# A change to a kernel

A Trainium2 kernel in Tile for eight cores. Each change is traced through the code before it is run; then its result is given, and at the end why.

## The inputs

From the reference program:

~~~python
kernel_name = 'mk_conv_preact_d4_conv_nchw256_r4_dbd8c4'
~~~

The reference program's inputs, by name, type and shape, before any split over the cores:

~~~text
x: bfloat16 [8, 64, 56, 56]
L0_conv_w1: bfloat16 [12, 64]
L0_conv_b1: bfloat16 [12]
L0_conv_w2: bfloat16 [576, 12]
L0_conv_b2: bfloat16 [576]
L0_conv_ws: bfloat16 [9, 64]
L0_conv_bs: bfloat16 [9]
L0_conv_fn_std: bfloat16 [576]
L1_conv_Wq: bfloat16 [8, 64]
L1_conv_bq: bfloat16 [8]
L1_conv_Wk: bfloat16 [8, 64]
L1_conv_bk: bfloat16 [8]
L1_conv_Wv: bfloat16 [64, 64]
L1_conv_bv: bfloat16 [64]
L2_conv_weight: bfloat16 [64, 64, 3, 3]
L2_conv_bias: bfloat16 [64]
L3_conv_q_w: bfloat16 [16, 64]
L3_conv_k_w: bfloat16 [16, 64]
L3_conv_v_w: bfloat16 [64, 64]
~~~

## The kernel

This version passes the check below.

~~~python
from contextlib import ExitStack
from concourse import bass, mybir
BF = mybir.dt.bfloat16
F32 = mybir.dt.float32
ALU = mybir.AluOpType
ACT = mybir.ActivationFunctionType
AX = mybir.AxisListType
C = 64
HH = 56
NT = HH * HH
NH = NT // 2
CH = 4
CW = 7 * HH
def input_shard_spec():
    return {"x": (("core_a", "core_b", "hbm"), None, None, None)}
def kernel(tc, ins, outs):
    nc = tc.nc
    V, S, G, T, SY = nc.vector, nc.scalar, nc.gpsimd, nc.tensor, nc.sync
    out = outs[0]
    x = ins["x"]
    with ExitStack() as st:
        ET = mybir.EngineType
        st.enter_context(tc.manual_schedule(engines={ET.DVE, ET.PE, ET.Activation, ET.Pool, ET.SP}))
        cp = st.enter_context(tc.sbuf_pool(name="const", bufs=1))
        wk = st.enter_context(tc.sbuf_pool(name="work", bufs=1))
        ap_ = st.enter_context(tc.sbuf_pool(name="attn", bufs=3))
        pre = ExitStack()
        ep = pre.enter_context(tc.sbuf_pool(name="early", bufs=1))
        zp = pre.enter_context(tc.sbuf_pool(name="zp", bufs=4))
        pp = pre.enter_context(tc.psum_pool(name="pp", bufs=4))
        psum = {"f": lambda dt=F32, w=512: pp.tile([128, w], dt, name="pt", tag="pt")}
        psum["d"] = None
        def acc():
            return pp.tile([128, 512], F32, name="acc", tag="acc")
        def sm(dt=F32, w=512):
            return psum["f"](dt, w)
        def ct(shape, dt, name):
            return cp.tile(shape, dt, name=name)
        xr = ep.tile([128, 57, HH], BF, name="xr")
        xf = x.rearrange("b c h w -> (b c) h w")
        SY.dma_start(out=xr[0:64, 1:29, :], in_=xf[:, 0:28, :])
        S.dma_start(out=xr[64:128, 0:28, :], in_=xf[:, 0:28, :])
        SY.dma_start(out=xr[0:64, 29:57, :], in_=xf[:, 28:56, :])
        S.dma_start(out=xr[64:128, 28:56, :], in_=xf[:, 28:56, :])
        ones128 = ct([128, 128], BF, "ones128")
        V.memset(ones128[:], 1.0)
        ident = ct([128, 128], BF, "ident")
        G.affine_select(out=ident[:], in_=ones128[:], pattern=[[-1, 128]], compare_op=ALU.is_equal,
                        fill=0.0, base=0, channel_multiplier=1)
        junk = ct([1, 4], F32, "junk")
        S.activation(out=junk[:, 0:1], in_=ones128[0:1, 0:1], func=ACT.Sqrt)
        ws_n = ct([9, C], BF, "ws_n")
        bs_n = ct([9, 1], BF, "bs_n")
        w1_n = ct([12, 2, C], BF, "w1_n")
        w2_n = ct([C, 9, 12], BF, "w2_n")
        b1_t = ct([12, 1], BF, "b1_t")
        b2_t = ct([128, 9], BF, "b2_t")
        fn_t = ct([128, 9], BF, "fn_t")
        G.dma_start(out=ws_n[:], in_=ins["L0_conv_ws"][:, :])
        G.dma_start(out=bs_n[:], in_=ins["L0_conv_bs"].rearrange("(k o) -> k o", o=1))
        S.dma_start(out=w2_n[:], in_=ins["L0_conv_w2"].rearrange("(c k) m -> c k m", k=9))
        SY.dma_start(out=w1_n[:], in_=ins["L0_conv_w1"][:, :].unsqueeze(1).broadcast_to([12, 2, C]))
        SY.dma_start(out=b1_t[:], in_=ins["L0_conv_b1"].rearrange("(k o) -> k o", o=1))
        for nm, t in (("L0_conv_b2", b2_t), ("L0_conv_fn_std", fn_t)):
            src = ins[nm].rearrange("(c k) -> c k", k=9)
            G.dma_start(out=t[0:64, :], in_=src)
            G.dma_start(out=t[64:128, :], in_=src)
        wc_n = ct([C, C, 9], BF, "wc_n")
        S.dma_start(out=wc_n[:], in_=ins["L2_conv_weight"].rearrange("o i u v -> o i (u v)"))
        wq1_n = ct([8, 2, C], BF, "wq1_n")
        wk1_n = ct([8, 2, C], BF, "wk1_n")
        bq1_t = ct([8, 1], BF, "bq1_t")
        bk1_t = ct([8, 1], BF, "bk1_t")
        wv1_n = ct([C, 2, C], BF, "wv1_n")
        bv1_t = ct([128, 1], BF, "bv1_t")
        b2c_t = ct([128, 1], BF, "b2c_t")
        wq_n = ct([16, 2, C], BF, "wq_n")
        wk_n = ct([16, 2, C], BF, "wk_n")
        wv_n = ct([C, 2, C], BF, "wv_n")
        SY.dma_start(out=wk1_n[:], in_=ins["L1_conv_Wk"][:, :].unsqueeze(1).broadcast_to([8, 2, C]))
        SY.dma_start(out=bq1_t[:], in_=ins["L1_conv_bq"].rearrange("(k o) -> k o", o=1))
        SY.dma_start(out=wv1_n[:], in_=ins["L1_conv_Wv"][:, :].unsqueeze(1).broadcast_to([C, 2, C]))
        SY.dma_start(out=wq1_n[:], in_=ins["L1_conv_Wq"][:, :].unsqueeze(1).broadcast_to([8, 2, C]))
        SY.dma_start(out=bk1_t[:], in_=ins["L1_conv_bk"].rearrange("(k o) -> k o", o=1))
        for h in range(2):
            SY.dma_start(out=bv1_t[64 * h:64 * h + 64, :], in_=ins["L1_conv_bv"].rearrange("(k o) -> k o", o=1))
            SY.dma_start(out=b2c_t[64 * h:64 * h + 64, :], in_=ins["L2_conv_bias"].rearrange("(k o) -> k o", o=1))
        SY.dma_start(out=wq_n[:], in_=ins["L3_conv_q_w"][:, :].unsqueeze(1).broadcast_to([16, 2, C]))
        SY.dma_start(out=wk_n[:], in_=ins["L3_conv_k_w"][:, :].unsqueeze(1).broadcast_to([16, 2, C]))
        SY.dma_start(out=wv_n[:], in_=ins["L3_conv_v_w"][:, :].unsqueeze(1).broadcast_to([C, 2, C]))
        V.memset(xr[0:64, 0:1, :], 0.0)
        V.memset(xr[64:128, 56:57, :], 0.0)
        bmask = ct([128, 128], BF, "bmask")
        V.memset(bmask[:], 0.0)
        V.memset(bmask[0:64, 0:64], 1.0)
        V.memset(bmask[64:128, 64:128], 1.0)
        ones1 = ct([1, 128], F32, "ones1")
        V.memset(ones1[:], 1.0)
        nhalf = ct([128, 1], F32, "nhalf")
        V.memset(nhalf[:], -0.5)
        er = ct([1, 2], F32, "er")
        V.memset(er[:, 0:1], 0.0)
        V.memset(er[:, 1:2], 1e-5)
        wst2 = ct([128, 2, 9], BF, "wst2")
        V.memset(wst2[:], 0.0)
        swid = ct([128, 128], BF, "swid")
        V.tensor_copy(out=swid[:, 0:64], in_=ident[:, 64:128])
        V.tensor_copy(out=swid[:, 64:128], in_=ident[:, 0:64])
        gm = ct([128, 128], F32, "gm")
        tA = ct([128, 128], BF, "tA")
        V.tensor_tensor(out=tA[:], in0=ident[:], in1=swid[:], op=ALU.add)
        tAv = tA[:].rearrange("p (n t) -> p n t", t=2)
        gmv = gm[:].rearrange("p (n t) -> p n t", t=2)
        V.tensor_tensor(out=tAv[:, :, 0], in0=tAv[:, :, 0], in1=tAv[:, :, 1], op=ALU.add)
        V.tensor_scalar(out=gmv, in0=tAv[:, :, 0].unsqueeze(2).broadcast_to([128, 64, 2]), scalar1=0.25,
                        scalar2=None, op0=ALU.mult)
        cm = ct([9, 9], F32, "cm")
        V.tensor_scalar(out=cm[:], in0=ident[0:9, 0:9], scalar1=-1.0 / 9.0, scalar2=None, op0=ALU.add)
        ones512 = ct([128, 512], BF, "ones512")
        G.memset(ones512[:], 1.0)
        def fill(n):
            if n:
                p = sm() if psum["d"] is None else psum["d"]
                for _ in range(n):
                    T.matmul(out=p[:], lhsT=ones128[:], rhs=ones512[:], start=True, stop=True)
        ws_f = ct([9, 2, C], F32, "ws_f")
        V.tensor_copy(out=ws_f[:], in_=ws_n[:].unsqueeze(1).broadcast_to([9, 2, C]))
        bs_f = ct([9, 1], F32, "bs_f")
        V.tensor_copy(out=bs_f[:], in_=bs_n[:])
        pw = sm()
        T.matmul(out=pw[:, 0:9], lhsT=ws_f[:].rearrange("k t c -> k (t c)"), rhs=cm[:], start=True, stop=True)
        T.matmul(out=pw[0:1, 16:25], lhsT=bs_f[:], rhs=cm[:], start=True, stop=True)
        for h in range(2):
            r = slice(64 * h, 64 * h + 64)
            V.tensor_copy(out=wst2[r, h, :], in_=pw[r, 0:9])
        bsr = ct([1, 26, 9], BF, "bsr")
        bsr2 = ct([1, 26, 9], BF, "bsr2")
        bsc = ct([1, 9], F32, "bsc")
        V.tensor_copy(out=bsc[:], in_=pw[0:1, 16:25])
        V.tensor_copy(out=bsr[:], in_=bsc[:].unsqueeze(1).broadcast_to([1, 26, 9]))
        V.tensor_tensor(out=bsr2[:], in0=bsc[:].unsqueeze(1).broadcast_to([1, 26, 9]), in1=bsr[:], op=ALU.subtract)
        tp = ep.tile([128, 57, HH + 2], BF, name="tp")
        t0 = ep.tile([128, 57, HH], BF, name="t0")
        G.memset(tp[:, :, 0:1], 0.0)
        G.memset(tp[:, :, HH + 1:HH + 2], 0.0)
        EK = ct([128, 9, 2, C], BF, "EK")
        G.memset(EK[:], 0.0)
        snc = ep.tile([128, NH], BF, name="snc")
        G.memset(snc[:], 0.0)
        G.tensor_copy(out=EK[0:18], in_=ident[0:18, 0:18].rearrange("p (h k) -> p k h", h=2).unsqueeze(3)
                      .broadcast_to([18, 9, 2, C]))
        p1 = sm(BF, 1024)
        T.transpose(out=p1[:, 0:12], in_=w1_n[:].rearrange("k t c -> k (t c)"), identity=ident[0:12, 0:12])
        w1T = ct([128, 12], BF, "w1T")
        S.activation(out=w1T[:], in_=p1[:, 0:12], func=ACT.Copy, scale=0.5)
        w2T = ct([12, 9, 2, C], BF, "w2T")
        p2 = sm(BF, 1024)
        for k in range(9):
            T.transpose(out=p2[0:12, 64 * k:64 * k + 64], in_=w2_n[:, k, :], identity=ident[0:64, 0:64])
        for h in range(2):
            S.activation(out=w2T[:, :, h, :], in_=p2[0:12, 0:576].rearrange("m (k c) -> m k c", k=9), func=ACT.Copy)
        def gn_stats(stats, tag, fills, mid=None):
            fill(fills[0])
            pg = sm()
            T.matmul(out=pg[:, 0:2], lhsT=ones1[:], rhs=er[:], start=True, stop=False)
            mv = wk.tile([128, 2], F32, name="mv" + tag)
            V.bn_aggr(out=mv[:], in_=stats[:].rearrange("p a b -> p (a b)"))
            V.scalar_tensor_tensor(out=mv[:, 1:2], in0=mv[:, 0:1], scalar=mv[:, 0:1], in1=mv[:, 1:2],
                                   op0=ALU.mult, op1=ALU.add)
            T.matmul(out=pg[:, 0:2], lhsT=gm[:], rhs=mv[:], start=False, stop=True)
            fill(fills[1])
            g2 = wk.tile([128, 2], F32, name="g2" + tag)
            V.tensor_copy(out=g2[:], in_=pg[:, 0:2])
            var = wk.tile([128, 1], F32, name="var" + tag)
            V.scalar_tensor_tensor(out=var[:], in0=g2[:, 0:1], scalar=g2[:, 0:1], in1=g2[:, 1:2],
                                   op0=ALU.mult, op1=ALU.subtract, reverse1=True)
            V.tensor_scalar(out=var[:], in0=var[:], scalar1=1e-5, scalar2=None, op0=ALU.max)
            a = wk.tile([128, 1], F32, name="a" + tag)
            G.tensor_tensor(out=a[:], in0=var[:], in1=nhalf[:], op=ALU.pow)
            if mid is not None:
                mid()
            return g2[:, 0:1], a, mv
        def norm(eng, dst, src, m, a, r=slice(0, 128)):
            eng.tensor_scalar(out=dst, in0=src, scalar1=m[r], scalar2=a[r, 0:1], op0=ALU.subtract, op1=ALU.mult)
        def mean_norm(m, a, mv, tag):
            mn = wk.tile([128, 1], BF, name="mn" + tag)
            V.tensor_scalar(out=mn[:], in0=mv[:, 0:1], scalar1=m, scalar2=a[:, 0:1], op0=ALU.subtract, op1=ALU.mult)
            return mn
        wct = wc_n[:].rearrange("o i k -> o k i")
        wneg = ct([C, 9, C], BF, "wneg")
        wtern = ct([C, 9, 2, C], BF, "wtern")
        def tern_a():
            V.tensor_scalar(out=wneg[:], in0=wct, scalar1=-0.05, scalar2=-1.0, op0=ALU.is_lt, op1=ALU.mult)
        def tern_b():
            V.scalar_tensor_tensor(out=wtern[:, :, 0, :], in0=wct, scalar=0.05, in1=wneg[:], op0=ALU.is_gt, op1=ALU.add)
        xa = xr[:, 1:57:2, :]
        st0 = wk.tile([128, CH, 6], F32, name="st0")
        for ch in range(CH):
            V.bn_stats(out=st0[:, ch, :], in_=xa[:, 7 * ch:7 * ch + 7, :])
        m0, a0, mv0 = gn_stats(st0, "0", (4, 5), tern_a)
        b0 = wk.tile([128, 1], F32, name="b0")
        V.scalar_tensor_tensor(out=b0[:], in0=m0, scalar=-1.0, in1=a0[:], op0=ALU.mult, op1=ALU.mult)
        x0a = ep.tile([128, 28, HH], BF, name="x0a")
        norm(V, x0a[:], xa, m0, a0)
        x0f = x0a[:].rearrange("p a b -> p (a b)")
        mn0 = mean_norm(m0, a0, mv0, "0")
        S.activation(out=tp[:, 0:29, 1:HH + 1], in_=xr[:, 0:29, :], func=ACT.Identity, scale=a0[:, 0:1], bias=b0[:, 0:1])
        G.tensor_scalar(out=t0[:], in0=xr[:], scalar1=a0[:, 0:1], scalar2=b0[:, 0:1], op0=ALU.mult, op1=ALU.add)
        pst = acc()
        T.matmul(out=pst[:, 0:234], lhsT=ones128[0:1, :], rhs=bsr[:].rearrange("p t k -> p (t k)"), start=True, stop=False)
        for t in range(13):
            n = min(128, NH - 128 * t)
            T.matmul(out=pst[0:n, 18 * t:18 * t + 18], lhsT=x0f[:, 128 * t:128 * t + n],
                     rhs=wst2[:].rearrange("p h k -> p (h k)"), start=False, stop=False)
        T.matmul(out=pst[:, 0:234], lhsT=ones128[0:1, :], rhs=bsr2[:].rearrange("p t k -> p (t k)"), start=False, stop=True)
        pm = acc()
        T.matmul(out=pm[0:12, 0:1], lhsT=w1T[:], rhs=mn0[:], start=True, stop=True)
        norm(V, tp[:, 29:57, 1:HH + 1], xr[:, 29:57, :], m0, a0)
        g0 = float(2.0 ** 0.5 / 3.0)
        sT = ep.tile([128, 26, 9], F32, name="sT")
        S.activation(out=sT[:], in_=pst[:, 0:234].rearrange("p (t k) -> p t k", k=9), func=ACT.Square)
        y1 = wk.tile([12, 1], BF, name="y1")
        V.tensor_scalar(out=y1[:], in0=pm[0:12, 0:1], scalar1=b1_t[:, 0:1], scalar2=0.0, op0=ALU.add, op1=ALU.max)
        fill(3)
        py = acc()
        for k in range(9):
            T.matmul(out=py[:, k:k + 1], lhsT=w2T[:, k].rearrange("m t c -> m (t c)"), rhs=y1[:], start=True, stop=True)
        ssq = wk.tile([128, 26], F32, name="ssq")
        V.tensor_reduce(out=ssq[:], in_=sT[:], axis=AX.X, op=ALU.add)
        S.activation(out=ssq[:], in_=ssq[:], func=ACT.Sqrt, scale=0.125 / (g0 * g0))
        y2 = wk.tile([128, 9], F32, name="y2")
        V.tensor_tensor(out=y2[:], in0=py[:, 0:9], in1=b2_t[:], op=ALU.add)
        yst = wk.tile([128, 6], F32, name="yst")
        V.bn_stats(out=yst[:], in_=y2[:])
        V.tensor_scalar(out=ssq[:], in0=ssq[:], scalar1=1e-10 / g0, scalar2=None, op0=ALU.add)
        V.reciprocal(out=ssq[:], in_=ssq[:])
        sn = ep.tile([128, 13, 18], BF, name="sn")
        V.tensor_tensor(out=sn[:].rearrange("p t (h k) -> p (t h) k", h=2),
                        in0=pst[:, 0:234].rearrange("p (t k) -> p t k", k=9),
                        in1=ssq[:].unsqueeze(2).broadcast_to([128, 26, 9]), op=ALU.mult)
        ymv = wk.tile([128, 2], F32, name="ymv")
        V.bn_aggr(out=ymv[:], in_=yst[:])
        ysd = wk.tile([128, 1], F32, name="ysd")
        V.tensor_scalar(out=ysd[:], in0=ymv[:, 1:2], scalar1=9.0 / 8.0, scalar2=0.0, op0=ALU.mult, op1=ALU.max)
        S.activation(out=ysd[:], in_=ysd[:], func=ACT.Sqrt)
        fill(7)
        prs = []
        for q in range(4):
            n0, n1 = 4 * q, min(13, 4 * q + 4)
            pr = sm()
            prs.append(pr)
            for t in range(n0, n1):
                n = min(128, NH - 128 * t)
                T.matmul(out=pr[0:18, 128 * (t - n0):128 * (t - n0) + n], lhsT=sn[0:n, t, :],
                         rhs=ident[0:n, 0:n], start=True, stop=True)
            w = min(NH, 512 * (q + 1)) - 512 * q
            if q % 2 == 0:
                S.activation(out=snc[0:18, 512 * q:512 * q + w], in_=pr[0:18, 0:w], func=ACT.Copy)
            else:
                V.tensor_copy(out=snc[0:18, 512 * q:512 * q + w], in_=pr[0:18, 0:w])
        G.memset(t0[0:64, 0:1, :], 0.0)
        G.memset(t0[64:128, 56:57, :], 0.0)
        G.memset(tp[0:64, 0:1, :], 0.0)
        G.memset(tp[64:128, 56:57, :], 0.0)
        DT = [1, 4, 7, 6]
        AT = [0, 2, 3, 5, 8]
        sbc = ep.tile([128, 4, NH], BF, name="sbc")
        zd = ep.tile([128, 4, 28, HH], BF, name="zd")
        for i, k in enumerate(DT):
            for h in range(2):
                SY.dma_start(out=sbc[64 * h:64 * h + 64, i, :],
                             in_=snc[9 * h + k:9 * h + k + 1, :].unsqueeze(1).broadcast_to([1, 64, NH]))
        V.tensor_scalar(out=ysd[:], in0=ysd[:], scalar1=1e-10, scalar2=None, op0=ALU.add)
        V.reciprocal(out=ysd[:], in_=ysd[:])
        V.tensor_scalar(out=y2[:], in0=y2[:], scalar1=ymv[:, 0:1], scalar2=ysd[:, 0:1], op0=ALU.subtract, op1=ALU.mult)
        cf = wk.tile([128, 9], BF, name="cf")
        V.tensor_tensor(out=cf[:], in0=y2[:], in1=fn_t[:], op=ALU.mult)
        DG = ep.tile([128, 9, 128], BF, name="DG")
        V.tensor_tensor(out=DG[:], in0=swid[:].unsqueeze(1).broadcast_to([128, 9, 128]),
                        in1=cf[:].unsqueeze(2).broadcast_to([128, 9, 128]), op=ALU.mult)
        def tapsrc(k, j0, nj):
            dy, dx = divmod(k, 3)
            r0 = 2 * j0 + dy
            if dx == 1:
                return t0[:, r0:r0 + 2 * nj - 1:2, :]
            return tp[:, r0:r0 + 2 * nj - 1:2, dx:dx + HH]
        x1 = wk.tile([128, 28, HH], BF, name="x1")
        st1 = wk.tile([128, CH, 6], F32, name="st1")
        x1f = x1[:].rearrange("p a b -> p (a b)")
        po1 = []
        for ch in range(CH):
            po = acc()
            po1.append(po)
            T.matmul(out=po[:, 0:CW], lhsT=swid[:], rhs=xa[:, 7 * ch:7 * ch + 7, :], start=True, stop=False)
        zz = {}
        def bcast(ch):
            for i, k in enumerate(AT):
                pb = sm()
                T.matmul(out=pb[:, 0:CW], lhsT=EK[:, k].rearrange("p h c -> p (h c)"), rhs=snc[:, CW * ch:CW * ch + CW],
                         start=True, stop=True)
                s_ = zp.tile([128, 7, HH], BF, name="ssb", tag="ssb", bufs=8)
                S.activation(out=s_[:], in_=pb[:, 0:CW].rearrange("p (a b) -> p a b", a=7), func=ACT.Copy)
                z = zp.tile([128, 7, HH], BF, name="z", tag="z", bufs=20)
                eng = G if i < 2 else V
                eng.tensor_tensor(out=z[:], in0=s_[:], in1=tapsrc(k, 7 * ch, 7), op=ALU.mult)
                zz[ch, i] = z
        def accum(ch):
            for i in (2, 3, 4, 0, 1):
                T.matmul(out=po1[ch][:, 0:CW], lhsT=DG[:, AT[i], :], rhs=zz[ch, i][:], start=False, stop=False)
        def dtap(i):
            V.tensor_tensor(out=zd[:, i], in0=sbc[:, i].rearrange("p (a b) -> p a b", b=HH), in1=tapsrc(DT[i], 0, 28),
                            op=ALU.mult)
        def daccum(i):
            for ch in range(CH):
                T.matmul(out=po1[ch][:, 0:CW], lhsT=DG[:, DT[i], :], rhs=zd[:, i, 7 * ch:7 * ch + 7, :],
                         start=False, stop=False)
        def fin(ch):
            V.tensor_tensor(out=zd[:, 3, 7 * ch:7 * ch + 7, :],
                            in0=sbc[:, 3, CW * ch:CW * ch + CW].rearrange("p (a b) -> p a b", b=HH),
                            in1=tapsrc(DT[3], 7 * ch, 7), op=ALU.mult)
            T.matmul(out=po1[ch][:, 0:CW], lhsT=DG[:, DT[3], :], rhs=zd[:, 3, 7 * ch:7 * ch + 7, :],
                     start=False, stop=True)
        def stat(ch):
            V.bn_stats(out=st1[:, ch, :], in_=po1[ch][:, 0:CW])
            S.activation(out=x1f[:, CW * ch:CW * ch + CW], in_=po1[ch][:, 0:CW], func=ACT.Copy)
        bcast(0)
        dtap(0)
        bcast(1)
        accum(0)
        daccum(0)
        dtap(1)
        bcast(2)
        accum(1)
        daccum(1)
        dtap(2)
        bcast(3)
        accum(2)
        daccum(2)
        fin(0)
        fin(1)
        fin(2)
        stat(0)
        stat(1)
        accum(3)
        fin(3)
        stat(2)
        stat(3)
        wk1T = ct([128, 8], BF, "wk1T")
        bqb = ct([8, 128], BF, "bqb")
        WV1 = ct([128, 128], BF, "WV1")
        bv1f = ct([128, 1], F32, "bv1f")
        b2cf = ct([128, 1], F32, "b2cf")
        G.memset(WV1[:], 0.0)
        G.tensor_scalar(out=bqb[:], in0=ones128[0:8, :], scalar1=bq1_t[:, 0:1], scalar2=None, op0=ALU.mult)
        G.tensor_copy(out=bv1f[:], in_=bv1_t[:])
        G.tensor_copy(out=b2cf[:], in_=b2c_t[:])
        p3 = sm(BF, 1024)
        T.transpose(out=p3[:, 0:8], in_=wk1_n[:].rearrange("k t c -> k (t c)"), identity=ident[0:8, 0:8])
        T.transpose(out=p3[:, 64:128], in_=wv1_n[:].rearrange("k t c -> k (t c)"), identity=ident[0:64, 0:64])
        S.activation(out=wk1T[:], in_=p3[:, 0:8], func=ACT.Copy, scale=0.5)
        for h in range(2):
            r = slice(64 * h, 64 * h + 64)
            S.activation(out=WV1[r, r], in_=p3[r, 64:128], func=ACT.Copy)
        S.activation(out=junk[:, 1:2], in_=x1f[0:1, NH - 1:NH], func=ACT.Sigmoid)
        m1, a1, mv1 = gn_stats(st1, "1", (3, 8), tern_b)
        xn1 = ep.tile([128, NH], BF, name="xn1")
        norm(V, xn1[:, 0:CW], x1f[:, 0:CW], m1, a1)
        mn1 = mean_norm(m1, a1, mv1, "1")
        norm(V, xn1[:, CW:2 * CW], x1f[:, CW:2 * CW], m1, a1)
        norm(V, xn1[:, 2 * CW:], x1f[:, 2 * CW:], m1, a1)
        vv = []
        for ch in range(CH):
            sl = slice(CW * ch, CW * ch + CW)
            pb = sm()
            T.matmul(out=pb[:, 0:CW], lhsT=WV1[:], rhs=xn1[:, sl], start=True, stop=True)
            v1 = zp.tile([128, CW], BF, name="v1", tag="v1")
            S.activation(out=v1[:], in_=pb[:, 0:CW], func=ACT.Identity, bias=bv1f[:, 0:1])
            vv.append(v1)
        pk = acc()
        T.matmul(out=pk[0:8, 0:1], lhsT=wk1T[:], rhs=mn1[:], start=True, stop=True)
        km = wk.tile([8, 1], BF, name="km")
        V.tensor_tensor(out=km[:], in0=pk[0:8, 0:1], in1=bk1_t[:], op=ALU.add)
        pu = acc()
        T.matmul(out=pu[:, 0:1], lhsT=wq1_n[:].rearrange("k t c -> k (t c)"), rhs=km[:], start=True, stop=True)
        T.matmul(out=pu[:, 1:2], lhsT=bqb[:], rhs=km[:], start=True, stop=True)
        ud = wk.tile([128, 2], F32, name="ud")
        V.tensor_copy(out=ud[:], in_=pu[:, 0:2])
        WU = wk.tile([128, 128], BF, name="WU")
        V.tensor_scalar(out=WU[:], in0=bmask[:], scalar1=ud[:, 0:1], scalar2=None, op0=ALU.mult)
        WC = ct([128, 2, 3, 128], BF, "WC")
        G.tensor_copy(out=wtern[:, :, 1, :], in_=wtern[:, :, 0, :])
        G.memset(WC[:], 0.0)
        xs = ep.tile([128, 29, HH + 2], BF, name="xs")
        G.memset(xs[:, :, 0:1], 0.0)
        G.memset(xs[:, :, HH + 1:HH + 2], 0.0)
        G.memset(xs[0:64, 0:1, :], 0.0)
        G.memset(xs[64:128, 28:29, :], 0.0)
        def tern_t():
            for u in range(3):
                p = sm(BF, 1024)
                for v in range(3):
                    T.transpose(out=p[:, 64 * v:64 * v + 64], in_=wtern[:, 3 * u + v].rearrange("o t i -> o (t i)"),
                                identity=ident[0:64, 0:64])
                pv = p[:, 0:192].rearrange("i (v o) -> i v o", v=3)
                lo = [(0, 64), (1, 0), (1, 64)][u]
                hi = [(0, 0), (0, 64), (1, 0)][u]
                S.activation(out=WC[0:64, lo[0], :, lo[1]:lo[1] + 64], in_=pv[0:64], func=ACT.Copy)
                S.activation(out=WC[64:128, hi[0], :, hi[1]:hi[1] + 64], in_=pv[64:128], func=ACT.Copy)
        x2 = wk.tile([128, NH], BF, name="x2")
        st2 = wk.tile([128, CH, 6], F32, name="st2")
        for ch in range(CH):
            sl = slice(CW * ch, CW * ch + CW)
            pb = sm()
            T.matmul(out=pb[:, 0:CW], lhsT=WU[:], rhs=xn1[:, sl], start=True, stop=True)
            at = zp.tile([128, CW], BF, name="at", tag="at")
            S.activation(out=at[:], in_=pb[:, 0:CW], func=ACT.Sigmoid, bias=ud[:, 1:2])
            tm = zp.tile([128, CW], BF, name="tm", tag="tm")
            V.tensor_tensor(out=tm[:], in0=vv[ch][:], in1=at[:], op=ALU.mult)
            V.tensor_tensor(out=x2[:, sl], in0=tm[:], in1=x1f[:, sl], op=ALU.add)
            V.bn_stats(out=st2[:, ch, :], in_=x2[:, sl])
        tern_t()
        S.activation(out=junk[:, 2:3], in_=at[0:1, 0:1], func=ACT.Exp)
        m2, a2, _ = gn_stats(st2, "2", (8, 8))
        x2r = x2[:].rearrange("p (a b) -> p a b", b=HH)
        j0 = 0
        for j1 in (8, 15, 22, 28):
            norm(V, xs[0:64, 1 + j0:1 + j1, 1:HH + 1], x2r[0:64, j0:j1], m2, a2, slice(0, 64))
            norm(V, xs[64:128, j0:j1, 1:HH + 1], x2r[64:128, j0:j1], m2, a2, slice(64, 128))
            j0 = j1
        WQ = ct([128, 2, 4, 32], BF, "WQ")
        WK = ct([128, 2, 4, 32], BF, "WK")
        WV = ct([128, 2, C], BF, "WV")
        G.memset(WQ[:], 0.0)
        G.memset(WK[:], 0.0)
        G.memset(WV[:], 0.0)
        VA = wk.tile([128, 26, 128], BF, name="VA")
        Kr = wk.tile([128, 2, 128], BF, name="Kr")
        p4 = sm(BF, 1024)
        for i, n in enumerate((wq_n, wk_n)):
            T.transpose(out=p4[:, 16 * i:16 * i + 16], in_=n[:].rearrange("k t c -> k (t c)"), identity=ident[0:16, 0:16])
        T.transpose(out=p4[:, 64:128], in_=wv_n[:].rearrange("k t c -> k (t c)"), identity=ident[0:64, 0:64])
        for h in range(2):
            r = slice(64 * h, 64 * h + 64)
            for i, W in enumerate((WQ, WK)):
                S.activation(out=W[r, h, :, 0:16], in_=p4[r, 16 * i:16 * i + 16].unsqueeze(1).broadcast_to([64, 4, 16]),
                             func=ACT.Copy)
            S.activation(out=WV[r, h, :], in_=p4[r, 64:128], func=ACT.Copy)
        G.memset(VA[:, 0:24, 64:128], 1.0)
        G.memset(VA[:, 24:26, :], 0.0)
        G.memset(VA[0:64, 24, 64:128], 1.0)
        G.memset(VA[64:128, 25, 64:128], 1.0)
        G.memset(Kr[:], 0.0)
        x3 = wk.tile([128, NH], BF, name="x3")
        st3 = wk.tile([128, CH, 6], F32, name="st3")
        for ch in range(CH):
            sl = slice(CW * ch, CW * ch + CW)
            pb = sm()
            for ab in range(2):
                for v in range(3):
                    T.matmul(out=pb[:, 0:CW], lhsT=WC[:, ab, v, :], rhs=xs[:, 7 * ch + ab:7 * ch + ab + 7, v:v + HH],
                             start=(ab == 0 and v == 0), stop=(ab == 1 and v == 2))
            V.scalar_tensor_tensor(out=x3[:, sl], in0=pb[:, 0:CW], scalar=b2cf[:, 0:1], in1=x2[:, sl],
                                   op0=ALU.add, op1=ALU.add)
            V.bn_stats(out=st3[:, ch, :], in_=x3[:, sl])
        m3, a3, _ = gn_stats(st3, "3", (5, 9))
        xn3 = wk.tile([128, NH], BF, name="xn3")
        for ch in range(CH):
            norm(V, xn3[:, CW * ch:CW * ch + CW], x3[:, CW * ch:CW * ch + CW], m3, a3)
        Qt = wk.tile([128, 28, 2, HH], BF, name="Qt")
        Kt = wk.tile([128, 2, NH], BF, name="Kt")
        def proj_q(pq, ch, h, eng):
            sl = slice(CW * ch, CW * ch + CW)
            T.matmul(out=pq[:, 0:CW], lhsT=WQ[:, h].rearrange("p g k -> p (g k)"), rhs=xn3[:, sl], start=True, stop=True)
            src = pq[:, 0:CW].rearrange("p (a b) -> p a b", b=HH)
            dst = Qt[:, 7 * ch:7 * ch + 7, 1 - h, :]
            if eng is S:
                S.activation(out=dst, in_=src, func=ACT.Copy)
            else:
                V.tensor_copy(out=dst, in_=src)
        def proj_k(pq, ch, h, eng):
            sl = slice(CW * ch, CW * ch + CW)
            T.matmul(out=pq[:, 0:CW], lhsT=WK[:, h].rearrange("p g k -> p (g k)"), rhs=xn3[:, sl], start=True, stop=True)
            if eng is S:
                S.activation(out=Kt[:, h, sl], in_=pq[:, 0:CW], func=ACT.Copy)
            else:
                V.tensor_copy(out=Kt[:, h, sl], in_=pq[:, 0:CW])
            if ch == 3:
                for j in range(2):
                    V.tensor_copy(out=Kr[:, j, 64 * j + 32 * h:64 * j + 32 * h + 32], in_=pq[:, CW - 32:CW])
        def proj_v(pv, q):
            for t in range(4 * q, 4 * q + 4):
                T.matmul(out=pv[:, 128 * (t - 4 * q):128 * (t - 4 * q) + 128], lhsT=xn3[:, 128 * t:128 * t + 128],
                         rhs=WV[:].rearrange("p h c -> p (h c)"), start=True, stop=True)
            V.tensor_copy(out=VA[:, 8 * q:8 * q + 8, 0:64], in_=pv[:].rearrange("p (t c) -> p t c", c=64))
        def proj_vr(pv):
            for j in range(4):
                T.matmul(out=pv[32 * j:32 * j + 32, 0:64], lhsT=xn3[:, 1536:1568], rhs=WV[:, j % 2, :], start=True, stop=True)
            for j in range(2):
                r = slice(64 * j, 64 * j + 64)
                V.tensor_copy(out=VA[r, 24 + j, 0:64], in_=pv[r, 0:64])
        for h in range(2):
            proj_q(sm(), 0, h, V)
            proj_k(sm(), 0, h, S)
        for h in range(2):
            proj_k(acc(), 1, h, V)
        proj_v(acc(), 0)
        pre.close()
        lp = st.enter_context(tc.sbuf_pool(name="late", bufs=1))
        ps = st.enter_context(tc.psum_pool(name="ps", bufs=2, reuse_waits="tile"))
        psum["f"] = lambda dt=F32, w=512: ps.tile([128, w], dt, name="sm", tag="sm")
        def big():
            return ps.tile([128, 3, 512], F32, name="big", tag="big")
        Qf = Qt[:].rearrange("p a t b -> p (a t b)")
        x3i = wk.tile([64, 28, 2, HH], BF, name="x3i")
        x3if = x3i[:].rearrange("p a t b -> p (a t b)")
        qb = [(512 * i, 512) for i in range(5)] + [(2560, 256), (2816, 256), (3072, 64)]
        osb, every = [], []
        for i, (q0, n) in enumerate(qb):
            osb.append(wk.tile([64, n], BF, name=f"osb{i}"))
            every.append(lp.tile([64, 8, n], BF, name=f"ev{i}"))
        def klhs(t, g):
            return Kt[32 * g:32 * g + 32, t % 2, 128 * (t // 2):128 * (t // 2) + 128]
        def tile_unit(b, ts):
            q0, n = qb[b]
            return ([(t, q0, n, n * i) for i, t in enumerate(ts)], [(b, t, n * i, n) for i, t in enumerate(ts)])
        units = []
        for b in (0, 2):
            units += [tile_unit(b, [t]) for t in range(24)]
            units += [([(-1, qb[b][0], 512, 0)], [(b, 24, 0, 512), (b + 1, 25, 0, 512)])]
            units += [tile_unit(b + 1, [t]) for t in range(24)]
        units += [tile_unit(4, [t]) for t in range(24)]
        units += [([(-1, qb[4][0], 512, 0)], [(4, 24, 0, 512), (5, 25, 0, 256), (-6, 25, 256, 256)])]
        for b in (5, 6):
            units += [tile_unit(b, [t, t + 1]) for t in range(0, 24, 2)]
        last = [tile_unit(7, list(range(8 * i, 8 * i + 8))) for i in range(3)]
        groups = [units[g:g + 3] for g in range(0, len(units), 3)] + [last, "rest"]
        po, held = {}, {}
        done = {i: 0 for i in range(len(qb))}
        incs = {}
        def finish(i, p):
            q0, n = qb[i]
            rc = ap_.tile([64, 512], F32, name="rc", tag="rc", bufs=2)
            if i == 0:
                pc = ap_.tile([128, 512], F32, name="pc", tag="pc", bufs=1)
                V.tensor_copy(out=pc[:, 0:n], in_=p)
                p = pc
            V.reciprocal(out=rc[:, 0:n], in_=p[64:128, 0:n])
            V.tensor_tensor(out=rc[:, 0:n], in0=p[0:64, 0:n], in1=rc[:, 0:n], op=ALU.mult)
            V.tensor_tensor(out=osb[i][:], in0=rc[:, 0:n], in1=x3if[:, q0:q0 + n], op=ALU.add)
        def av(b, t, rhs):
            if b < 0:
                held[-b] = (t, rhs)
                return
            if b in held:
                t_, rhs_ = held.pop(b)
                av(b, t_, rhs_)
            if b not in po:
                po[b] = sm()[:, 0:qb[b][1]]
            T.matmul(out=po[b], lhsT=VA[:, t, :], rhs=rhs, start=(done[b] == 0), stop=(done[b] == 24))
            done[b] += 1
            if done[b] == 25:
                finish(b, po[b])
                send(b)
        def s_group(grp):
            pb = big()
            A = ap_.tile([128, 3, 512], BF, name="A", tag="A", bufs=8)
            if grp == "rest":
                q0 = qb[7][0]
                T.matmul(out=pb[:, 0, 0:64], lhsT=Kr[0:32, 0], rhs=Qf[0:32, q0:q0 + 64], start=True, stop=True)
                S.activation(out=A[:, 0, 0:64], in_=pb[:, 0, 0:64], func=ACT.Exp)
                return A
            for j, (sp, _) in enumerate(grp):
                r = slice(32 * j, 32 * j + 32)
                for t, q0, n, c0 in sp:
                    if t >= 0:
                        T.matmul(out=pb[:, j, c0:c0 + n], lhsT=klhs(t, j), rhs=Qf[r, q0:q0 + n], start=True, stop=True)
                    else:
                        for d in range(2):
                            T.matmul(out=pb[:, j, :], lhsT=Kr[r, d], rhs=Qf[r, q0 + 512 * d:q0 + 512 * d + 512],
                                     start=(d == 0), stop=(d == 1))
            S.activation(out=A[:], in_=pb[:], func=ACT.Exp)
            return A
        def av_group(grp, A):
            if grp == "rest":
                av(7, 24, A[:, 0, 0:64])
                return
            for j, (_, apieces) in enumerate(grp):
                for b, t, c0, n in apieces:
                    av(b, t, A[:, j, c0:c0 + n])
        of = out.rearrange("b c h w -> c b (h w)")
        LAG = 2
        As = {}
        nextav = [0]
        def step(g):
            As[g] = s_group(groups[g])
        def avs(upto):
            while nextav[0] <= upto:
                g = nextav[0]
                av_group(groups[g], As.pop(g))
                nextav[0] += 1
        pj = [sm()]
        psum["d"] = pj[0]
        def send(i):
            pend.append(i)
        def real_send(i):
            incs[i] = cc.remote_dma_broadcast_einops(every[i][:], osb[i][:], remote_sem=cc.sems[i],
                                                     repeat="R p f -> S p R f")
        pend = []
        G.tensor_copy(out=x3i[:, :, 1, :], in_=x3[0:64].rearrange("p (a b) -> p a b", b=HH))
        G.tensor_copy(out=x3i[:, :, 0, :], in_=x3[64:128].rearrange("p (a b) -> p a b", b=HH))
        with tc.collective(replica_groups=[list(range(8))], shared_outs=[e[:] for e in every], sems=len(qb)) as cc:
            send = real_send
            P = pj[0]
            side = {0: [lambda: proj_k(P, 2, 0, V)], 1: [lambda: proj_k(P, 2, 1, V), lambda: fill(1)], 2: [lambda: proj_v(P, 1)],
                    3: [lambda: proj_k(P, 3, 0, V)], 4: [lambda: proj_k(P, 3, 1, V)], 5: [lambda: proj_v(P, 2)],
                    6: [lambda: proj_vr(P)], 7: [lambda: proj_q(P, 1, 1, V)], 9: [lambda: proj_q(P, 2, 0, V)],
                    10: [lambda: proj_q(P, 2, 1, V)], 11: [lambda: proj_q(P, 3, 0, V)], 12: [lambda: proj_q(P, 3, 1, V)]}
            for g in range(len(groups)):
                step(g)
                for f in side.get(g, []):
                    f()
                if g >= LAG:
                    avs(g - LAG)
                if g == 6:
                    proj_q(P, 1, 0, V)
            avs(len(groups) - 1)
            for i in range(len(qb)):
                cc.wait_inc(cc.sems[i], incs[i], acquire=[every[i][:]])
                SY.dma_start(out=of[:, :, qb[i][0]:qb[i][0] + qb[i][1]], in_=every[i][:])
~~~

## The check

Each version is built for the chip and then run in the instruction-level simulator with its race detector on. The run must end, and the outputs must be finite and agree with the reference within bounds. A version can fail by a data race, a semaphore race, a deadlock, NaN or inf, wrong values, a read of memory that it has not written, or a refusal by the build. The simulator fills memory that was never written with NaN and refuses most reads of bytes that still belong to an earlier tile. Tile gives a tile its slot at its first write; tiles of one tag take their slots in the order in which the code first writes them, while other ready work may be reordered; a deadlock over slots is found when the kernel is built.

## Change 1, to the kernel above

~~~diff
--- before.py
+++ after.py
@@ -433,6 +433,12 @@
         G.memset(WQ[:], 0.0)
         G.memset(WK[:], 0.0)
         G.memset(WV[:], 0.0)
+        WN = ct([128, 2, 2, 16], BF, "WN")
+        G.memset(WN[:], 0.0)
+        identf = ct([128, 128], F32, "identf")
+        G.tensor_copy(out=identf[:], in_=ident[:])
+        qk2 = wk.tile([128, 2, 26], F32, name="qk2")
+        G.memset(qk2[:], 0.0)
         VA = wk.tile([128, 26, 128], BF, name="VA")
         Kr = wk.tile([128, 2, 128], BF, name="Kr")
         p4 = sm(BF, 1024)
@@ -445,6 +451,7 @@
                 S.activation(out=W[r, h, :, 0:16], in_=p4[r, 16 * i:16 * i + 16].unsqueeze(1).broadcast_to([64, 4, 16]),
                              func=ACT.Copy)
             S.activation(out=WV[r, h, :], in_=p4[r, 64:128], func=ACT.Copy)
+            S.activation(out=WN[r, h], in_=p4[r, 0:32].rearrange("p (a k) -> p a k", a=2), func=ACT.Copy)
         G.memset(VA[:, 0:24, 64:128], 1.0)
         G.memset(VA[:, 24:26, :], 0.0)
         G.memset(VA[0:64, 24, 64:128], 1.0)
@@ -547,7 +554,9 @@
             V.reciprocal(out=rc[:, 0:n], in_=p[64:128, 0:n])
             V.tensor_tensor(out=rc[:, 0:n], in0=p[0:64, 0:n], in1=rc[:, 0:n], op=ALU.mult)
             V.tensor_tensor(out=osb[i][:], in0=rc[:, 0:n], in1=x3if[:, q0:q0 + n], op=ALU.add)
-        def av(b, t, rhs):
+        held_fin = []
+        pbt, At = {}, {}
+        def av(b, t, rhs, redo=False):
             if b < 0:
                 held[-b] = (t, rhs)
                 return
@@ -558,12 +567,16 @@
                 po[b] = sm()[:, 0:qb[b][1]]
             T.matmul(out=po[b], lhsT=VA[:, t, :], rhs=rhs, start=(done[b] == 0), stop=(done[b] == 24))
             done[b] += 1
-            if done[b] == 25:
-                finish(b, po[b])
-                send(b)
-        def s_group(grp):
-            pb = big()
-            A = ap_.tile([128, 3, 512], BF, name="A", tag="A", bufs=8)
+            if done[b] == 25 and not redo:
+                if held_fin is not None:
+                    held_fin.append(b)
+                else:
+                    finish(b, po[b])
+                    send(b)
+        def s_group(grp, pb=None, A=None):
+            if pb is None:
+                pb = big()
+                A = ap_.tile([128, 3, 512], BF, name="A", tag="A", bufs=8)
             if grp == "rest":
                 q0 = qb[7][0]
                 T.matmul(out=pb[:, 0, 0:64], lhsT=Kr[0:32, 0], rhs=Qf[0:32, q0:q0 + 64], start=True, stop=True)
@@ -580,49 +593,133 @@
                                      start=(d == 0), stop=(d == 1))
             S.activation(out=A[:], in_=pb[:], func=ACT.Exp)
             return A
-        def av_group(grp, A):
+        def av_group(grp, A, redo=False):
             if grp == "rest":
-                av(7, 24, A[:, 0, 0:64])
+                av(7, 24, A[:, 0, 0:64], redo)
                 return
             for j, (_, apieces) in enumerate(grp):
                 for b, t, c0, n in apieces:
-                    av(b, t, A[:, j, c0:c0 + n])
+                    av(b, t, A[:, j, c0:c0 + n], redo)
         of = out.rearrange("b c h w -> c b (h w)")
         LAG = 2
         As = {}
         nextav = [0]
         def step(g):
-            As[g] = s_group(groups[g])
+            pbt[g] = big()
+            At[g] = ap_.tile([128, 3, 512], BF, name="A", tag="A", bufs=8)
+            As[g] = s_group(groups[g], pbt[g], At[g])
+            if g > 10:
+                pbt.clear()
+                At.clear()
         def avs(upto):
             while nextav[0] <= upto:
                 g = nextav[0]
                 av_group(groups[g], As.pop(g))
                 nextav[0] += 1
-        pj = [sm()]
-        psum["d"] = pj[0]
-        def send(i):
-            pend.append(i)
-        def real_send(i):
-            incs[i] = cc.remote_dma_broadcast_einops(every[i][:], osb[i][:], remote_sem=cc.sems[i],
-                                                     repeat="R p f -> S p R f")
-        pend = []
+        P = sm()
+        psum["d"] = P
         G.tensor_copy(out=x3i[:, :, 1, :], in_=x3[0:64].rearrange("p (a b) -> p a b", b=HH))
         G.tensor_copy(out=x3i[:, :, 0, :], in_=x3[64:128].rearrange("p (a b) -> p a b", b=HH))
+        def norms(t0_, t1_):
+            nt = t1_ - t0_
+            for t in range(t0_, t1_):
+                n = min(128, NH - 128 * t)
+                T.matmul(out=P[0:n, 64 * (t - t0_):64 * (t - t0_) + 64], lhsT=xn3[:, 128 * t:128 * t + n],
+                         rhs=WN[:].rearrange("p h a k -> p (h a k)"), start=True, stop=True)
+            for n, a, b in ((128, t0_, min(t1_, 12)), (32, 12, t1_)):
+                if b <= a:
+                    continue
+                w = 64 * (b - a)
+                c0 = 64 * (a - t0_)
+                sq = ap_.tile([128, 512], BF, name="sq", tag="sq", bufs=1)
+                V.tensor_copy(out=sq[0:n, 0:w], in_=P[0:n, c0:c0 + w])
+                V.tensor_tensor(out=sq[0:n, 0:w], in0=sq[0:n, 0:w], in1=sq[0:n, 0:w], op=ALU.mult)
+                V.tensor_reduce(out=qk2[0:n, :, 2 * a:2 * b].rearrange("p a (t h) -> p t h a", h=2),
+                                in_=sq[0:n, 0:w].rearrange("p (t h a k) -> p t h a k", h=2, a=2, k=16), axis=AX.X, op=ALU.add)
+        flag = wk.tile([1, 1], mybir.dt.int32, name="flag")
+        qkm = wk.tile([128, 2], F32, name="qkm")
+        qk1 = wk.tile([1, 3], F32, name="qk1")
+        def bound():
+            V.tensor_reduce(out=qkm[:], in_=qk2[:], axis=AX.X, op=ALU.max)
+            for a in range(2):
+                T.matmul(out=P[0:1, 128 * a:128 * a + 128], lhsT=qkm[:, a:a + 1], rhs=identf[:], start=True, stop=True)
+            V.tensor_reduce(out=qk1[:, 0:2], in_=P[0:1, 0:256].rearrange("p (a q) -> p a q", a=2), axis=AX.X, op=ALU.max)
+            V.tensor_tensor(out=qk1[:, 2:3], in0=qk1[:, 0:1], in1=qk1[:, 1:2], op=ALU.mult)
+            V.tensor_scalar(out=flag[:], in0=qk1[:, 2:3], scalar1=70.0 * 70.0, scalar2=None, op0=ALU.is_gt)
+        side = {0: [lambda: proj_k(P, 2, 0, V)], 1: [lambda: proj_k(P, 2, 1, V), lambda: fill(1)], 2: [lambda: proj_v(P, 1)],
+                3: [lambda: proj_k(P, 3, 0, V)], 4: [lambda: proj_k(P, 3, 1, V)], 5: [lambda: proj_v(P, 2)],
+                6: [lambda: proj_q(P, 1, 0, V)], 7: [lambda: norms(0, 8)], 8: [lambda: proj_q(P, 2, 1, V)],
+                9: [lambda: proj_q(P, 3, 1, V)]}
+        late = {5: [lambda: proj_vr(P)], 6: [lambda: proj_q(P, 1, 1, V)], 7: [lambda: norms(8, 13), lambda: proj_q(P, 2, 0, V)],
+                8: [lambda: proj_q(P, 3, 0, V)], 9: [lambda: bound()]}
+        NG = 10
+        for g in range(NG):
+            step(g)
+            for f in side.get(g, []):
+                f()
+            if g >= LAG:
+                avs(g - LAG)
+            for f in late.get(g, []):
+                f()
+        avs(NG - 2)
+        rv = nc.values_load(flag[0:1, 0:1], min_val=0, max_val=1)
+        with tc.If(rv > 0):
+            pbs = [pbt[NG - 2], pbt[NG - 1]]
+            As_ = [At[NG - 2], At[NG - 1]]
+            Kf = Kt[:].rearrange("p h n -> p (h n)")
+            mx = wk.tile([128, 25, 3], F32, name="mx")
+            V.memset(mx[:], 0.0)
+            for t in range(25):
+                n = min(128, NT - 128 * t)
+                for u in range(3):
+                    pb = pbs[(3 * t + u) % 2]
+                    cs = range(3 * u, min(7, 3 * u + 3))
+                    for c_ in cs:
+                        T.matmul(out=pb[0:n, c_ - 3 * u, 0:448], lhsT=Qf[0:32, 128 * t:128 * t + n],
+                                 rhs=Kf[0:32, 448 * c_:448 * c_ + 448], start=True, stop=True)
+                    V.tensor_reduce(out=mx[0:n, t, u:u + 1], in_=pb[0:n, 0:len(cs), 0:448], axis=AX.XY, op=ALU.max)
+            nm = wk.tile([128, 25], F32, name="nm")
+            V.tensor_reduce(out=nm[:], in_=mx[:], axis=AX.X, op=ALU.max)
+            V.tensor_scalar(out=nm[:], in0=nm[:], scalar1=-1.0, scalar2=None, op0=ALU.mult)
+            nh = wk.tile([128, 2, 25], BF, name="nh")
+            V.tensor_copy(out=nh[:, 0], in_=nm[:])
+            V.tensor_tensor(out=nh[:, 1], in0=nm[:], in1=nh[:, 0], op=ALU.subtract)
+            Lm = wk.tile([128, 128], BF, name="Lm")
+            V.memset(Lm[:], 0.0)
+            for t in range(25):
+                n = min(128, NT - 128 * t)
+                for i in range(2):
+                    V.tensor_copy(out=Lm[:, 16 + i:128:32], in_=nh[:, i, t:t + 1].broadcast_to([128, 4]))
+                T.matmul(out=pbs[t % 2][:, 0, 0:n], lhsT=Lm[0:n, :], rhs=ident[0:n, 0:n], start=True, stop=True)
+                V.tensor_tensor(out=Qf[:, 128 * t:128 * t + n], in0=Qf[:, 128 * t:128 * t + n], in1=pbs[t % 2][:, 0, 0:n], op=ALU.add)
+            ind = wk.tile([128, 3], F32, name="ind")
+            for i in range(2):
+                V.tensor_reduce(out=ind[:, i:i + 1], in_=ident[:, 16 + i:128:32], axis=AX.X, op=ALU.add)
+            V.tensor_tensor(out=ind[:, 2:3], in0=ind[:, 0:1], in1=ind[:, 1:2], op=ALU.add)
+            V.tensor_scalar(out=Kf, in0=Kf, scalar1=ind[:, 2:3], scalar2=None, op0=ALU.add)
+            for j in range(2):
+                kr = Kr[:, j, 64 * j:64 * j + 64]
+                V.tensor_scalar(out=kr, in0=kr, scalar1=ind[:, 2:3], scalar2=None, op0=ALU.add)
+            keep = dict(done)
+            for b in (0, 1):
+                done[b] = 0
+            for g in range(NG):
+                A = As_[1] if g == NG - 1 else As_[0]
+                s_group(groups[g], pbs[g % 2], A)
+                if g < NG - 1:
+                    av_group(groups[g], A, redo=True)
+            assert done == keep
         with tc.collective(replica_groups=[list(range(8))], shared_outs=[e[:] for e in every], sems=len(qb)) as cc:
-            send = real_send
-            P = pj[0]
-            side = {0: [lambda: proj_k(P, 2, 0, V)], 1: [lambda: proj_k(P, 2, 1, V), lambda: fill(1)], 2: [lambda: proj_v(P, 1)],
-                    3: [lambda: proj_k(P, 3, 0, V)], 4: [lambda: proj_k(P, 3, 1, V)], 5: [lambda: proj_v(P, 2)],
-                    6: [lambda: proj_vr(P)], 7: [lambda: proj_q(P, 1, 1, V)], 9: [lambda: proj_q(P, 2, 0, V)],
-                    10: [lambda: proj_q(P, 2, 1, V)], 11: [lambda: proj_q(P, 3, 0, V)], 12: [lambda: proj_q(P, 3, 1, V)]}
-            for g in range(len(groups)):
+            def send(i):
+                incs[i] = cc.remote_dma_broadcast_einops(every[i][:], osb[i][:], remote_sem=cc.sems[i],
+                                                         repeat="R p f -> S p R f")
+            for b in held_fin:
+                finish(b, po[b])
+                send(b)
+            held_fin = None
+            for g in range(NG, len(groups)):
                 step(g)
-                for f in side.get(g, []):
-                    f()
-                if g >= LAG:
-                    avs(g - LAG)
-                if g == 6:
-                    proj_q(P, 1, 0, V)
+                avs(g - LAG)
             avs(len(groups) - 1)
             for i in range(len(qb)):
                 cc.wait_inc(cc.sems[i], incs[i], acquire=[every[i][:]])
~~~

### Trace

1. Hunks in order.
   - Const and work tiles WN, identf and qk2 are added, with Pool memsets and a Pool copy.
   - An Activation copy p4 → WN is added.
   - `av` gains `held_fin` and `redo`; `s_group` accepts an existing PSUM tile and A tile.
   - `step` records pbt and At. P becomes a plain name.
   - `norms`, `bound` and flag are new; side and late are re-planned over ten groups.
   - A register load and a `tc.If` block with a redo path are added.
   - The collective now opens after group 9.

2. WN. `WN[r, h]` is [64, 2, 16] and the source is `p4[r, 0:32]` split "p (a k)". p4 columns 0–15 hold the wq transpose and 16–31 the wk transpose, both written just above. Pool zeroes the whole tile first, so the off-diagonal halves are defined. Output and input share partitions r. Activation reading bf16 from PSUM is legal.

3. Does P stay within one bank in `norms`? norms(0,8) writes eight 64-column blocks, 512 fp32, exactly one bank. The second loop entry (32, 12, 8) is skipped. norms(8,13) writes blocks 0–3 on 128 partitions and block 4, t=12, on n = min(128, 1568-1536) = 32. The entry (128, 8, 12) reads columns 0–255; (32, 12, 13) reads 256–319 on 32 partitions. Every byte read was written in that call.
   The square is bf16 in SBUF and the reduction goes to F32 qk2, so no low-precision accumulator appears. Output columns 2a:2b regrouped as p t h a match the input p t h a k reduced over k. qk2 partitions 32–127 for t=12 keep the zero from the memset.

4. `bound`. The qkm reduction covers both rows of qk2. Two fp32 matmuls with lhsT [128,1] and rhs identf write P[0:1, 0:128] and P[0:1, 128:256]. Each has start=True; the Trainium skill's PSUM page says a first matmul clears bits and not data, so the first result survives the second. The maximum, product and comparison then write flag as int32. One PSUM operand per vector instruction: legal.

5. Are projections ready before use after the re-plan?
   - Keys: group g takes tiles 3g to 3g+2. Group 4 (tiles 12–14) reads columns 768–1023 and needs chunk 2, projected at sides 0 and 1. Group 7 (tiles 21–23) ends at 1535 and needs chunk 3, at sides 3 and 4.
   - Values: tile 8 is in group 2, consumed at g=4, with proj_v(1) at side 2. Tile 16 is in group 5, consumed at g=7, with proj_v(2) at side 5. Tile 24 is in group 8, with proj_vr at late 5.
   - Queries: group 8 holds unit 24, reading columns 0–1023. Chunk 0 ends at 784; chunk 1 is written at side 6 and late 6. Chunks 2 and 3 are complete by side 9, so `Qf` is full before the If.

6. PSUM slots. ps holds two "sm" banks and two three-bank "big" tiles, eight banks in all. P takes one sm and po[0] the other at g=2. avs(8) handles units 24–26: the piece (0,24) brings done[0] to 25, but `held_fin.append(0)` defers finish. The piece (1,25) then asks for po[1] while po[0] is still live. Can that wait for ever? P's last access is in `bound`, called at late 9, and avs(NG - 2) comes after that loop. So P's slot is free for po[1], and its release depends only on earlier work. psum["d"] still names P, but the last `fill` is at side 1. po[2] is requested only after `finish(0)`, which stands at the head of the collective.

7. big and A tiles. Groups 0–9 alternate the two big slots; pbt[8] and pbt[9] are the last two, so the If writes only live tiles. The next big tile, for group 10, is first written after the If. Does the reference kept in pbt block reuse? The base code keeps every po[b] in a dictionary while reusing two slots, and the Tile text makes a release depend on accessors, so no. A has eight slots; At[0] was consumed at g=2, before group 8's tile is written. At[8] is read by avs(8), then may be rewritten; At[9] is the object in As[9], read later by avs(9).

8. Bookkeeping in the redo. Before it done[0]=25 and done[1]=3 (tile 25, then 0 and 1). Resetting both and replaying groups 0–8 gives 25 and 3 again, so the assert holds. redo=True keeps finish from being listed twice. start fires at done=0 for each bank, so sums restart. Group 9 recomputes only A, into At[9].

9. Redo arithmetic. Rows 16–31 of each 32-row strip of Qt and Kt are zero from the padded weights. Maxima: t runs 0 to 24, n=128, finally 64. u=2 has one chunk, so seven chunks of 448 = 3136 keys. Lm columns 16+i, step 32, carry minus the maximum as a high and low bf16; Lm transposed through ident adds them to rows 16 and 17. ind is 1 on those rows and is added to Kf and to the used columns of Kr. The unused Kr columns stay zero, which keeps the d=0,1 accumulation separated. Logits become s minus the maximum. mx is zeroed first, so the short tile reads defined data. The path is right whether or not it is taken.

10. Would a taken branch leave inf behind? Group exponentials run before the If. The base code never subtracts a maximum and passes on these inputs, so those exponentials are finite either way.

11. The If and the register load. flag is written by VectorE and read by `nc.values_load`; Tile traces accesses and emits the semaphores, and the If is a discrete unit. How that load synchronises under `manual_schedule` is not in the printed lines. The Trainium skill does not say.

12. Names and closures. `held_fin`, `send` and `P` are kernel-scope names read late by closures. `def send` in the collective precedes the first call, because until then completions are only listed. held_fin becomes None before step 10, so later blocks finish and send at once. avs(8) at g=10 is a no-op; avs(9) follows at g=11.

13. Space. Growth is roughly 3 KB per partition: sq 1 KB, identf 512 B, mx 300 B, the rest smaller. A rough total of const, work, attn, early and zp is about 192,000 bytes against about 208 KiB usable, so the margin is more than 5 KiB.

14. Weighing. No fault is established. The riskiest new access is po[1] taking a bank while po[0] is held; the line that closes it is `9: [lambda: bound()]`, the last use of P, ahead of `avs(NG - 2)`. The residual doubt is the runtime branch under manual scheduling. The forecast is a pass.

Verdict before the run: it passes the check (chance of passing: 73 in 100).

### Result

The version passed the check.

## Why change 1 passed

A near version deadlocked:

~~~text
concourse.bass_interp.DeadlockException: Deadlock detected!
Tile sm_1053 (needed by I-1054, InstMatmult from kernel.py::568) is waiting for a slot of tag 'sm' (without tag= or offset=, a tile's tag is its name) of pool 'ps' (bufs=2); all of that tag's slots are held by sm_888, sm_922.
If the tiles on a line above must be live at the same time, raise bufs= for their tag or give some of them another tag.
Core 0, ins I-1055, InstMatmult from kernel.py::568 deadlocked waiting for instruction I-1054, InstMatmult from kernel.py::568 to start in instruction I-1055
[cut]
~~~

From that version to this one:

~~~diff
--- before.py
+++ after.py
@@ -691,6 +691,6 @@
                 for i in range(2):
                     V.tensor_copy(out=Lm[:, 16 + i:128:32], in_=nh[:, i, t:t + 1].broadcast_to([128, 4]))
-                T.matmul(out=P[:, 0:n], lhsT=Lm[0:n, :], rhs=ident[0:n, 0:n], start=True, stop=True)
-                V.tensor_tensor(out=Qf[:, 128 * t:128 * t + n], in0=Qf[:, 128 * t:128 * t + n], in1=P[:, 0:n], op=ALU.add)
+                T.matmul(out=pbs[t % 2][:, 0, 0:n], lhsT=Lm[0:n, :], rhs=ident[0:n, 0:n], start=True, stop=True)
+                V.tensor_tensor(out=Qf[:, 128 * t:128 * t + n], in0=Qf[:, 128 * t:128 * t + n], in1=pbs[t % 2][:, 0, 0:n], op=ALU.add)
             ind = wk.tile([128, 3], F32, name="ind")
             for i in range(2):
~~~

The tightest place is the "sm" tag of pool `ps`, which has `bufs=2`. `P` and `po[0]` hold both slots. After group 8, `avs(NG - 2)` appends block 0 to `held_fin`, so `finish(0)`, the last reader of `po[0]`, runs only in the collective, after the `tc.If`. The same group's piece (1, 25) then first writes `po[1]`. Only `P` can give way.

Here it does: its last access is in `bound()`, at late 9, ahead of `avs(NG - 2)`. Inside the If, the transposed maxima go through `pbs[t % 2][:, 0, 0:n]`, that is, the two big tiles that are already live.

The near version wrote `P[:, 0:n]` at that spot. Its `P` had to live into the If, while the `po[1]` matmul stood before it. The message fits: sm_1053 waits with all slots held by sm_888 and sm_922, and line 568 is the matmul in `av`. It gives no variable names, but `P` and the `po` tiles are the only ones of this tag, and `po[1]` is the third of them to be written, so it is `po[1]` against `P` and `po[0]`. The rule, from the message and the code: a tile whose last access is held behind a new first write of its tag, as by the engine order that `manual_schedule` fixes here, cannot supply that write's slot. By the check, a deadlock over slots is found when the kernel is built, so the near version gave no outputs to compare.

On a chip. No chip run of this version is shown, and a pass in the simulator leaves that open.

The trace in hindsight. The forecast was right, for the real reason. Step 6 decided it: "P's last access is in `bound`", so `po[1]` gets P's slot while `po[0]` stays held; step 7 adds that "the If writes only live tiles". Recounted: two sm slots plus two three-bank big tiles make eight banks; group 8 is units 24–26, leaving done at 25 and 3; seven chunks of 448 make 3136.

Step 5 is incomplete: tile 18 in group 6 already reaches column 1279, past chunk 3's start at 1176, and sides 3 and 4 still precede it.

Step 11 rested on unprinted code; the pass settles that the load and branch build and run. Step 13's total was a rough sum. Whether the redo arm of steps 8 and 9 was executed, no output shows.

To carry over. When a change defers a tile's last reader past a branch, count that tag's slots at the next first write before the branch, and check that no line inside the branch still uses the tile that was meant to free its slot.
